# A change to a kernel

A Trainium2 kernel in raw Bass. Each change is traced through the code before it is run; then its result is given, and at the end why.

## The inputs

From the reference program:

~~~python
kernel_name = 'mk_metaformer_d1_conv_nchw512_r4_e4b340'
~~~

The reference program's inputs, by name, type and shape:

~~~text
x: float32 [16, 128, 32, 32]
L0_conv_Wq: float32 [8, 128, 16]
L0_conv_Wk: float32 [8, 128, 16]
L0_conv_Wv: float32 [8, 128, 16]
L0_conv_Wproj: float32 [128, 128]
L0_conv_bproj: float32 [128]
L0_ffn_w_gating: float32 [128, 16]
L0_ffn_w1: float32 [16, 128, 512]
L0_ffn_w2: float32 [16, 512, 128]
~~~

## The kernel

This version passes the check below. Parts that the changes do not touch are left out, as marked.

~~~python
from contextlib import ExitStack
import concourse.bass as bass
from concourse import mybir
FP32 = mybir.dt.float32
F32R = mybir.dt.float32r
BF16 = mybir.dt.bfloat16
I32 = mybir.dt.int32
ALU = mybir.AluOpType
ACT = mybir.ActivationFunctionType
AX = mybir.AxisListType
P = 128
B, C, T = 16, 128, 1024
H, D = 8, 16
HG = 4
G = H // HG
TB = T // P
HALF = T // 2
SCALE = 1.0 / float(D) ** 0.5
LN1_EPS, LN2_EPS = 1e-6, 1e-5
STAGES = G * 2
UNITS = TB * HG
SLOTS = STAGES * UNITS
LEAD = 45
MSLOT = 24
RING = 3
PRING = 16
NORMS = 14
BUSY = (3, 4, 5, 6, 7, 18, 19, 20, 21)
WEIGH_AT = [None] * UNITS
for _n in range(-1, UNITS // 4 - 1):
    WEIGH_AT[4 * _n + 6 if _n else 7] = _n
Q_PART = (0, 0, 1)
K_PART = (0, 1, 0)
STACK = 16 * len(Q_PART)
STACK_MOVES = 2 * len(Q_PART) * 2
MPARTS = 2
SIDES = 2
LAYERS = HG // SIDES
SIDE = P // SIDES
MROWS = MPARTS * HG
MAX_ROWS = SIDE - MPARTS
E = 16
HID = 512
HC = HID // P
CAP = T * 2 * 2 // E
GATE_EPS = 1e-9
REG = B * T + P
ROWW = C + 4
SKIP = 1 << 20
BLOCKS = 2 * B * T // P + E
XR = 8
WR = 4
WLEAD = 3
TAB_STEPS = 29
EARLY = 12
EARLY_BLOCKS = EARLY * 2 * T // P + E
EARLY_ROUND = EARLY_BLOCKS // XR + 1
ROUNDS = BLOCKS // XR
FULL_BLOCKS = (EARLY * 2 * T - E * (P - 1)) // P
LOAD_ROUND, TABLE_ROUND = 18, 19
assert XR * LOAD_ROUND <= FULL_BLOCKS and XR * TABLE_ROUND + WLEAD <= FULL_BLOCKS
QUARTER = E // 4
ROUTE_A, ROUTE_B = 23, 30
def wait(eng, sem, value):
    if isinstance(value, int) and value <= 0:
        return
    eng.wait_ge(sem, value)
def wait_apart(eng, passed, sem, value):
    wait(eng, sem, value)
    if not isinstance(value, int):
        eng.sem_inc(passed, 1)
def ring_free(n):
    return n - RING + 1 if n % SLOTS >= SLOTS % RING else n - SLOTS % RING + 1
def norms_before(b, s):
    return NORMS * b + (-4, 0, 3, 6, 10)[s + 1]
def metaformer(nc, x, wq, wk, wv, wproj, bproj, wgate, w1, w2, out):
    ctx = ExitStack()
    with ctx:
        def sb(name, shape, dt=FP32):
            return ctx.enter_context(nc.sbuf_tensor("sb_" + name, shape, dt))
        def sem(name):
            return ctx.enter_context(nc.semaphore(name))
        x_v = x.rearrange("b c h w -> b c (h w)")
        out_v = out.rearrange("b c h w -> b c (h w)")
        sorted_rows = nc.dram_tensor("sorted_rows", (E * REG + P, ROWW), FP32, kind="Internal").ap()
        expert_out = nc.dram_tensor("expert_out", (2 * B * T, C), FP32, kind="Internal").ap()
        w2_dram = nc.dram_tensor("w2_dram", (E, HID, C), FP32, kind="Internal").ap()
        table_dram = nc.dram_tensor("table_dram", (2, 3 * P), I32, kind="Internal").ap()
# ... lines 89 to 101 left out
        o_n = arena_c[:, 5 * T:6 * T].rearrange("p (s n d) -> p s n d", s=2, n=HALF // 32)
        at = 0
        def cut(n):
            nonlocal at
            at += n
            return arena_c[:, at - n:at]
        w1_blk = cut(WR * HID).rearrange("p (s h) -> p s h", s=WR)
        w2_blk = cut(WR * HID).rearrange("p (s h) -> p s h", s=WR)
# ... lines 110 to 129 left out
        o_rec = sb("o_rec", [P, HALF // 32])
        m_red = sb("m_red", [P, 2, UNITS])
        m_neg = sb("m_neg", [P, 2, HG * HG])
        m_parts_f = sb("m_parts", [P, HG, SIDES, MPARTS, LAYERS])
# ... lines 134 to 148 left out
        before = counts[:, 0:TB * 3 * E].rearrange("p (j m e) -> p j m e", j=TB, m=3)
# ... lines 150 to 182 left out
        banks = ctx.enter_context(nc.psum_tensor("banks", [P, 8, HALF], FP32))
        ps_score, ps_max = banks[:, 0:RING], banks[:, RING:2 * RING]
        ps_pv, misc = banks[:, 6], banks[:, 7]
        def misc_of(b):
            return banks[:, 4] if b == B - 1 else misc
        ps_h, ps_xt = banks[:, 0:2], banks[:, 6:8]
        ps_o = [banks[:, 2 + s % 2, s // 2 * P:(s // 2 + 1) * P] for s in range(WR)]
        def y_of(b, k):
            if b >= EARLY:
                return late_y[:, b - EARLY, k]
            if b % 2 == 0:
                return (tok, xt)[k][:, :, :]
            return v_rows if k == 0 else flat_rows[:, 0:T].rearrange("p (j d) -> p j d", j=TB)
        def o_of(b):
            if b >= EARLY:
                return x1_all[:, b, :]
            return res[:, :] if b % 2 == 0 else flat_rows[:, T:2 * T]
        def ps_y(b, half):
            return banks[:, 2 * (b % 2) + half, :] if b >= EARLY else banks[:, 4 + half, :]
        setup = sem("setup")
        key_rows = sem("key_rows")
# ... lines 204 to 283 left out
        SETUP = 19
        SETUP_IDENT = 2
        KEY_ROWS = 2 * SIDES
        WEIGHTS = (2 + 1 + H + 1 + 1) * 16
        STACKED = STACK_MOVES * 16
        block = ctx.enter_context(nc.Block())
        @block.sync
        def _(sp):
            def load_x(b):
                wait_apart(sp, sp_passed, xt_psum, 2 * b)
                sp.dma_start(x_in[:, :], x_v[b] if isinstance(b, int) else x_v[bass.ds(b, 1)].rearrange(
                    "a c t -> (a c) t")).then_inc(x_loaded, 16)
            def load_res(b):
                wait_apart(sp, sp_passed, x1_stored, 16 * b)
                wait_apart(sp, sp_passed, lg_psum, b)
                wait_apart(sp, sp_passed, tt_psum, 2 * b)
                sp.dma_start(res[:, :], x_v[b] if isinstance(b, int) else x_v[bass.ds(b, 1)].rearrange(
                    "a c t -> (a c) t")).then_inc(res_loaded, 16)
            def stack(b, g, l, moves, unit):
                for n, move in enumerate(moves):
                    o, r, s = move // (len(Q_PART) * SIDES), move // SIDES % len(Q_PART), move % SIDES
                    level = (Q_PART, K_PART)[o][r]
                    wait(sp, scores_ready, unit + n)
                    wait(sp, qk_parts, 8 * b + 4 * (o + 1))
                    to, of = SIDE * s + 16 * r, 64 * g + 32 * s + 16 * l
                    sp.dma_start(stacks_f[to:to + 16, o, g, l, :],
                                 parts[of:of + 16, o, level, :]).then_inc(stacked[g][l], 16)
            def load_m(b, s):
                g, half = s % STAGES // 2, s % 2
                wait_apart(sp, sp_passed, m_copied, STAGES * b + s + 1)
                for side in range(SIDES):
                    to = SIDE * side + MAX_ROWS
                    sp.dma_start(stacks_f[to:to + MPARTS, 0, g, :, half * HALF:(half + 1) * HALF],
                                 m_row[MPARTS * LAYERS * side:MPARTS * LAYERS * (side + 1), :]).then_inc(m_loaded, 16)
            def store_x1(b):
                wait_apart(sp, sp_passed, x1_ready, 2 * (b + 1))
                dst = x1_all[:, b, :] if isinstance(b, int) else x1_all[:, bass.ds(b, 1), :].rearrange(
                    "p a t -> p (a t)")
                sp.dma_start(dst, x1[:, :]).then_inc(x1_stored, 16)
# ... lines 323 to 339 left out
            def batch(b, first, last):
                at = SLOTS * b
                stack(b, 1, 0, every, at + 1)
                if not first:
                    store_x1(b - 1)
                stack(b, 1, 1, every[:9], at + 15)
                load_m(b, 1)
                stack(b, 1, 1, every[9:], at + 26)
                if not last and b + 2 < B:
                    load_x(b + 2)
                load_res(b)
                load_m(b, 2)
                if not last:
                    stack(b + 1, 0, 0, every, at + 65)
                    stack(b + 1, 0, 1, every[:9], at + 78)
                load_m(b, 3)
                if not last:
                    stack(b + 1, 0, 1, every[9:], at + 90)
                    load_m(b, 4)
            for b in range(B):
# ... lines 360 to 362 left out
            def load_w2(q):
                es = slice(QUARTER * q, QUARTER * (q + 1))
                sp.dma_start(w2_all[:, es], w2_rows[:, es]).then_inc(w2_loaded, 16)
            def load_w1(q):
                es = slice(QUARTER * q, QUARTER * (q + 1))
                sp.wait_ge(pv_done, 32 * (B - 1) + 29 + q)
                sp.dma_start(w1_all[:, es, :], w1_rows[:, es, :]).then_inc(w1_loaded, 16)
# ... lines 370 to 373 left out
            def load_table(i, cols):
                sp.wait_ge(tab_steps, TAB_STEPS * (i + 1))
                for n in range(2):
                    sp.dma_start(table_dram[n].rearrange("(p c) -> p c", p=P), blk_i[:, n, :]).then_inc(tab_out, 16)
                sp.wait_ge(tab_out, 32 * (i + 1))
                sp.dma_start(tables[i][:, :, 0:cols], table_dram[:, 0:cols].rearrange("(o n) b -> o n b", o=1)).then_inc(
                    tab_in, 16)
# ... lines 381 to 391 left out
            def pad_half(half):
                sp.reg_load(pad_regs, pad_place[0:1, half * E // 2:(half + 1) * E // 2])
                for reg in pad_regs:
                    row = sp.snap(reg, min_val=0, max_val=E * REG)
                    sp.dma_start(sorted_rows[bass.ds(row, P), :], pad_row[:, :]).then_inc(pads_written, 16)
            sp.wait_ge(tab_in, 16)
            sp.wait_ge(scattered, 256 * EARLY)
            def load_block(r, s, table):
                i = XR * r + s
                row = sp.value_load(table[0:1, 1, i:i + 1] if isinstance(i, int) else table[0:1, 1, bass.ds(i, 1)],
                                    min_val=0, max_val=E * REG)
                wait_apart(sp, sp_passed, y_scaled, i - XR + 1)
                wait_apart(sp, sp_passed, dest_copied, i - XR + 1)
                sp.dma_start(blk_in[:, s, :], sorted_rows[bass.ds(row, P), :]).then_inc(blk_loaded[s], 16)
            def load_y(b):
                if b < EARLY:
                    wait(sp, yt_psum, 2 * (b - 1))
                for k in range(2):
                    sp.dma_start(y_of(b, k), expert_out[k * B * T + b * T:k * B * T + (b + 1) * T, :].rearrange(
                        "(j p) d -> p j d", p=P)).then_inc(
                            y_loaded[b % 2] if b < EARLY else late_loaded[b - EARLY], 16)
            def store_out(b):
                wait(sp, out_ready, 2 * (b + 1))
                sp.dma_start(out_v[b], o_of(b)).then_inc(out_stored[b % 2], 16)
# ... lines 416 to 431 left out
            for r in range(EARLY_ROUND, ROUNDS):
                b = 2 * (r - EARLY_ROUND)
                for s in range(XR):
                    load_block(r, s, tables[1])
                    if s == 4 and b < EARLY:
                        for t in range(WR):
                            sp.wait_ge(y_stored[t], 16 * EARLY_BLOCKS // WR)
                        load_y(b)
                    if s == 5 and 0 < b <= EARLY:
                        store_out(b - 2)
                    if s == 7 and b < EARLY:
                        load_y(b + 1)
                    if s == 1 and b >= 4:
                        store_out(b - 3)
            store_out(EARLY - 1)
# ... lines 447 to 458 left out
        def _(gp):
            n = 0
            def step(inst):
                nonlocal n
                n += 1
                inst.then_inc(setup, 1)
            def eye(view, pattern, cm, base_, op, fill):
                gp.wait_ge(setup, n)
                step(nc.gpsimd.affine_select(out=view, in_=view, compare_op=op, fill=fill, base=base_,
                                             pattern=pattern, channel_multiplier=cm))
# ... lines 469 to 496 left out
            def ln_factors(b, which, eps, stats_done, done):
                wait_apart(gp, gp_passed, stats_done, 16 * (b + 1))
                nc.gpsimd.tensor_scalar(ln_var[:, which, :], mean_var[:, which, :, 1], 1.0, eps,
                                        ALU.mult, ALU.add).then_inc(done, 1)
                nc.gpsimd.tensor_scalar(neg_mean[:, which, :], mean_var[:, which, :, 0], -1.0, 0.0,
                                        ALU.mult, ALU.add).then_inc(done, 1)
                wait_apart(gp, gp_passed, done, 3 * b + 2)
                nc.gpsimd.tensor_tensor(out=rstd[:, which, :], in0=ln_var[:, which, :], in1=neg_half[:, :],
                                        op=ALU.pow).then_inc(done, 1)
                wait_apart(gp, gp_passed, done, 3 * b + 3)
            def normalise_x(b):
                ln_factors(b, 0, LN1_EPS, ln1_stats, ln1_scale)
                for j in range(TB):
                    nc.gpsimd.tensor_scalar(xt[:, j, :], xt[:, j, :], neg_mean[:, 0, j:j + 1], rstd[:, 0, j:j + 1],
                                            ALU.add, ALU.mult).then_inc(xt_normed, 1)
            def split_qk(b, i):
                o, half = i // 2, i % 2
                cols = slice(half * HALF, (half + 1) * HALF)
                wait_apart(gp, gp_passed, qk_copied, 4 * b + i + 1)
                nc.gpsimd.tensor_scalar(parts_r[:, o, 0, cols], parts[:, o, 1, cols], 1.0, 0.0, ALU.mult,
                                        ALU.add).then_inc(qk_parts, 1)
                wait_apart(gp, gp_passed, qk_parts, 8 * b + 2 * i + 1)
                nc.gpsimd.tensor_tensor(out=parts_r[:, o, 1, cols], in0=parts[:, o, 1, cols],
                                        in1=parts[:, o, 0, cols], op=ALU.subtract).then_inc(qk_parts, 1)
            def place_v(b, g):
                wait_apart(gp, gp_passed, v_copied, 2 * (b + 1))
                wait_apart(gp, gp_passed, pv_done, 32 * b - 32 + 16 * (g + 1))
                nc.gpsimd.tensor_scalar(v_pad[:, :, HG * g:HG * g + HG, 0:D], v_st[:, :, HG * g:HG * g + HG, :],
                                        1.0, 0.0, ALU.mult, ALU.add).then_inc(v_placed, 1)
            def add_bias(b):
                wait_apart(gp, gp_passed, res_loaded, 16 * (b + 1))
                r3 = res[:, :].rearrange("p (j c) -> p j c", j=TB)
                nc.gpsimd.tensor_tensor(out=r3, in0=r3, in1=bias[:, :].unsqueeze(1).to_broadcast([P, TB, C]),
                                        op=ALU.add).then_inc(res_ready, 1)
            def normalise_tokens(b):
                ln_factors(b, 1, LN2_EPS, ln2_stats, ln2_scale)
                wait_apart(gp, gp_passed, scattered, 256 * b)
                for j in range(TB):
                    yield
                    nc.gpsimd.tensor_scalar(rows[:, 0, j, 0:C], tok[:, j, :], neg_mean[:, 1, j:j + 1],
                                            rstd[:, 1, j:j + 1], ALU.add, ALU.mult).then_inc(rows_normed, 1)
            def fold(out, tile, op, step, after):
                n, src = E // 2, tile
                while n:
                    dst = folds[:, :, 0:n] if n > 1 else out.unsqueeze(2)
                    step(nc.gpsimd.tensor_tensor(out=dst, in0=src[:, :, 0:n], in1=src[:, :, n:2 * n], op=op))
                    src = folds
                    if n > 1:
                        yield
                        after()
                    n //= 2
            def place_rows(b):
                count = [0]
                def step(inst):
                    inst.then_inc(route_b, 1)
                    count[0] += 1
                def after():
                    wait_apart(gp, gp_passed, route_b, ROUTE_B * b + count[0])
                def over(t):
                    return t.unsqueeze(1).to_broadcast([P, TB, E])
# ... lines 557 to 591 left out
                yield
                after()
                for k, mask, start in ((0, m1, base), (1, m2s, base2)):
                    step(nc.gpsimd.tensor_tensor(out=tmp[:, :, :], in0=before[:, :, 2 * k, :], in1=over(start[:, :]),
                                                 op=ALU.add))
                    yield
                    after()
                    step(nc.gpsimd.tensor_tensor(out=tmp[:, :, :], in0=tmp[:, :, :], in1=mask, op=ALU.mult))
                    yield
                    after()
                    yield from fold(small[:, 8 + k, :], tmp, ALU.add, step, after)
                    yield
                    after()
                step(nc.gpsimd.tensor_tensor(out=base[:, :], in0=base2[:, :], in1=totals[:, 2, :], op=ALU.add))
                yield
                after()
                wait_apart(gp, gp_passed, routed_parts, 4 * (b + 1))
                nc.gpsimd.tensor_scalar(dest_f[:, :, :], dest_f[:, :, :], float(T), None,
                                        ALU.add).then_inc(dest_next, 1)
                nc.gpsimd.tensor_copy(place[:, :, :], small[:, 8:10, :]).then_inc(routed, 1)
                wait_apart(gp, gp_passed, dest_next, b + 1)
                assert count[0] == ROUTE_B, count
            def keep_counts():
                wait(gp, route_b, ROUTE_B * EARLY)
                nc.gpsimd.tensor_copy(early_base[:, :], base[:, :]).then_inc(early_counted, 1)
            def scatter(b, n, unit=None):
                k, j = n // TB, n % TB
                if n == 0:
                    wait(gp, routed, b + 1)
                    wait(gp, rows_copied, 2 * (b + 1))
                if unit is not None:
                    wait(gp, scores_ready, unit)
                nc.gpsimd.indirect_dma_start(
                    out=sorted_rows[:, :], out_offset=bass.IndirectOffsetOnAxis(ap=place[:, k, j:j + 1], axis=0),
                    in_=rows[:, k, j, :], in_offset=None).then_inc(scattered, 16)
            gp.wait_ge(weights_in, WEIGHTS)
            normalise_x(0)
            place_v(0, 0)
            def batch(b, first, last):
                at = SLOTS * b
                rest = range(8, 16) if b > 1 else range(0)
                for n in rest[:1]:
                    scatter(b - 2, n, at + 1)
                place_v(b, 1)
                for n in rest[1:5]:
                    scatter(b - 2, n, at + 4 * (n - 8) + 1)
                if not last:
                    normalise_x(b + 1)
                for n in rest[5:]:
                    scatter(b - 2, n, at + 4 * (n - 8) + 1)
                if not first:
                    for _ in normalise_tokens(b - 1):
                        pass
                if not last:
                    for i in range(4):
                        split_qk(b + 1, i)
                    place_v(b + 1, 0)
                add_bias(b)
                if not first:
                    for _ in place_rows(b - 1):
                        pass
                    if b == EARLY:
                        keep_counts()
                    for n in range(16 if last else 8):
                        scatter(b - 1, n, at + 96 + (2 if last else 4) * n)
            for b in range(B):
                batch(b, b == 0, b == B - 1)
            def scatter_y(r, s):
                wait_apart(gp, gp_passed, y_scaled, XR * r + s + 1)
                wait_apart(gp, gp_passed, dest_copied, XR * r + s + 1)
                nc.gpsimd.indirect_dma_start(
                    out=expert_out[:, :], out_offset=bass.IndirectOffsetOnAxis(ap=blk_dest[:, s % WR:s % WR + 1], axis=0),
                    in_=blk_y[:, s % WR, :], in_offset=None, bounds_check=2 * B * T - 1,
                    oob_is_err=False).then_inc(y_stored[s % WR], 16)
            normed = normalise_tokens(B - 1)
            placed = place_rows(B - 1)
            for i in range(15 * XR):
                scatter_y(i // XR, i % XR)
                if 14 <= i < 23:
                    next(normed, None)
                if 54 <= i < 85:
                    next(placed, None)
                if 86 <= i < 118 and i % 2 == 0:
                    scatter(B - 1, (i - 86) // 2)
            with gp.Fori(15, BLOCKS // XR) as r:
                for s in range(XR):
                    scatter_y(r, s)
        @block.scalar
        def _(act):
            def exp_unit(b, u):
                wait(act, scores_ready, SLOTS * b + u + 1)
                if u % 4 == 0:
                    wait(act, pv_done, 32 * b + (u - PRING) // 4 + 1)
                nc.scalar.activation(probs[:, u % PRING, :], ps_score[:, u % RING, :], ACT.Exp,
                                     scale=SCALE).then_inc(exp_done, 1)
            def copy_xt(b, half):
                wait(act, xt_psum, 2 * b + half + 1)
                wait(act, v_psum, 2 * b)
                nc.scalar.activation(xt[:, 4 * half:4 * half + 4, :],
                                     misc[:, :].rearrange("p (j c) -> p j c", j=4), ACT.Copy).then_inc(xt_copied, 1)
            def copy_qk(b, i):
                o, half = i // 2, i % 2
                wait(act, qk_psum, 4 * b + i + 1)
                if i == 0:
                    for g in range(G):
                        for l in range(LAYERS):
                            wait(act, stacked[g][l], STACKED * b)
                nc.scalar.activation(parts[:, o, 1, half * HALF:(half + 1) * HALF], misc[:, :],
                                     ACT.Copy).then_inc(qk_copied, 1)
            def copy_v(b, half):
                wait(act, v_psum, 2 * b + half + 1)
                wait(act, v_placed, 2 * b)
                nc.scalar.activation(v_st[:, 4 * half:4 * half + 4, :, :].rearrange("p j h d -> p j (h d)"),
                                     misc[:, :].rearrange("p (j n) -> p j n", j=4), ACT.Copy).then_inc(v_copied, 1)
            def copy_m(b, s):
                k = STAGES * b + s
                wait(act, m_psum, k + 1)
                wait(act, m_loaded, 16 * SIDES * k)
                nc.scalar.activation(m_row[0:MROWS, :], misc[0:MROWS, :], ACT.Copy).then_inc(m_copied, 1)
            def copy_tokens(b, half):
                wait(act, tt_psum, 2 * b + half + 1)
                wait(act, rows_normed, TB * b)
                nc.scalar.activation(tok[:, 4 * half:4 * half + 4, :],
                                     misc_of(b)[:, :].rearrange("p (j c) -> p j c", j=4), ACT.Copy).then_inc(tok_copied, 1)
            def gate_exponentials(b):
                wait(act, gate_shifted, b + 1)
                nc.scalar.activation(tmp[:, :, :], gat[:, :, :], ACT.Exp).then_inc(gate_exp, 1)
            def copy_rows(b, half):
                wait(act, rows_normed, TB * (b + 1))
                wait(act, scattered, 256 * b)
                js = slice(4 * half, 4 * half + 4)
                nc.scalar.activation(rows[:, 1, js, 0:C], rows[:, 0, js, 0:C], ACT.Copy).then_inc(rows_copied, 1)
            def copy_counts(b):
                wait(act, cs_psum, b + 1)
                wait(act, routed, b)
                nc.scalar.activation(counts[:, :], misc_of(b)[:, 0:TB * 3 * E + 3 * E], ACT.Copy).then_inc(cs_taken, 1)
            copy_xt(0, 0)
            copy_xt(0, 1)
            for i in range(4):
                copy_qk(0, i)
            copy_v(0, 0)
            copy_v(0, 1)
            copy_m(0, 0)
            def batch(b, first, last):
                for u in range(SLOTS):
                    exp_unit(b, u)
                    if not last:
                        if u == 2:
                            copy_xt(b + 1, 0)
                        if u == 6:
                            copy_xt(b + 1, 1)
                        if u == 33:
                            copy_qk(b + 1, 0)
                        if u == 42:
                            copy_qk(b + 1, 1)
                        if u == 45:
                            copy_qk(b + 1, 2)
                        if u == 49:
                            copy_qk(b + 1, 3)
                        if u == 52:
                            copy_v(b + 1, 0)
                        if u == 55:
                            copy_v(b + 1, 1)
                    if not first:
                        if u == 21:
                            copy_tokens(b - 1, 0)
                        if u == 23:
                            copy_tokens(b - 1, 1)
                        if u == 41:
                            gate_exponentials(b - 1)
                        if u in (74, 82):
                            copy_rows(b - 1, (u - 74) // 8)
                        if u == 78:
                            copy_counts(b - 1)
                    if u % UNITS == MSLOT + 1 and not (last and u > 96):
                        copy_m(b, u // UNITS + 1)
            batch(0, True, False)
            for b in range(1, B - 1):
                batch(b, False, False)
            batch(B - 1, False, True)
            def copy_block(r, s):
                i = XR * r + s
                wait(act, blk_tr, i + 1)
                wait(act, hid_psum, i - 1)
                nc.scalar.activation(blk_xt[:, s % 2, :], ps_xt[:, s % 2, 0:P], ACT.Copy).then_inc(blk_tr_copied, 1)
            def block_relu(r, s):
                i = XR * r + s
                wait(act, hid_psum, i + 1)
                wait(act, y_psum, i - 1)
                nc.scalar.activation(hid[:, s % 2, :], ps_h[:, s % 2, :], ACT.Relu).then_inc(hid_done, 1)
            def scale_y(r, s):
                i = XR * r + s
                wait(act, y_stored[s % WR], 16 * (XR // WR * r + s // WR))
                wait(act, y_psum, i + 1)
                nc.scalar.activation(blk_y[:, s % WR, :], ps_o[s % WR], ACT.Copy,
                                     scale=blk_in[:, s % XR, C + 1:C + 2]).then_inc(y_scaled, 1)
            copy_block(0, 0)
            for i in range(7 * XR):
                r, s = i // XR, i % XR
                copy_block(r, s + 1)
                block_relu(r, s)
                if i:
                    scale_y(r, s - 1)
                if i in (2, 5):
                    copy_tokens(B - 1, i // 5)
                if i == 22:
                    gate_exponentials(B - 1)
                if i in (28, 30):
                    copy_rows(B - 1, (i - 28) // 2)
                if i == 52:
                    copy_counts(B - 1)
            with act.Fori(7, ROUNDS - 1) as r:
                for s in range(XR):
# ... lines 805 to 814 left out
        def _(dve):
            def take_max(b, m):
                s, u = m // UNITS, m % UNITS
                side, kh, tl = u % SIDES, u // SIDES % 2, u // (2 * SIDES)
                at = (tl * SIDES + side) * 2 + kh
                wait(dve, max_ready, SLOTS * b + m + 1)
                nc.vector.tensor_reduce(out=m_red[:, s % 2, at:at + 1], in_=ps_max[:, m % SLOTS % RING, :], axis=AX.X,
                                        op=ALU.max).then_inc(max_taken, 1)
            def row_maxima(b, s):
                k = STAGES * b + s
                wait(dve, max_taken, UNITS * (k + 1))
                wait(dve, m_split, 2 * (k - 1))
                nc.vector.tensor_reduce(out=m_neg[:, s % 2, :],
                                        in_=m_red[:, s % 2, :].rearrange("p (n s) -> p n s", s=2),
                                        axis=AX.X, op=ALU.max, negate=True).then_inc(m_ready, 1)
            def split_m(b, s, step):
                k = STAGES * b + s
                neg = m_neg[:, s % 2, :].rearrange("p (l t s) -> p t s l", l=LAYERS, t=HG)
                wait(dve, m_split, 2 * k + step)
                if step == 0:
                    wait(dve, m_ready, k + 1)
                    wait(dve, m_psum, k)
                    nc.vector.tensor_copy(m_parts[:, :, :, 0, :], neg).then_inc(m_split, 1)
                if step == 1:
                    nc.vector.tensor_tensor(out=m_parts[:, :, :, 1, :], in0=neg, in1=m_parts_f[:, :, :, 0, :],
                                            op=ALU.subtract).then_inc(m_split, 1)
            def divide(b, s, step):
# ... lines 842 to 849 left out
                if step == 2:
                    nc.vector.tensor_tensor(out=o_n[:, half, :, D * g:D * (g + 1)], in0=o_t[:, :, 0:D],
                                            in1=o_rec[:, :].unsqueeze(2).to_broadcast([P, HALF // 32, D]),
                                            op=ALU.mult).then_inc(norm_steps, 1)
                if step == 3 and g == G - 1:
                    wait(dve, pj_psum, 2 * b if s >= 0 else 2 * (b - 1))
                    nc.vector.transpose(att[:, half * HALF:(half + 1) * HALF],
                                        o_n[:, half, :, :].rearrange("p n d -> p (n d)")).then_inc(norm_steps, 1)
            def norm_stats(b, which, copied, done, j):
                src = xt if which == 0 else tok
                wait(dve, copied, 2 * b + j // 4 + 1)
                nc.vector.bn_stats(stats[:, which, j, :], src[:, j, :]).then_inc(done, 1)
            def norm_means(b, which, done):
                wait_apart(dve, dve_passed, done, 16 * b + TB)
                for j in range(TB):
                    nc.vector.bn_aggr(mean_var[:, which, j, :], stats[:, which, j:j + 1, :]).then_inc(done, 1)
            def add_residual(b, half):
                cols = slice(half * HALF, (half + 1) * HALF)
                wait(dve, pj_psum, 2 * b + half + 1)
                wait(dve, res_ready, b + 1)
                nc.vector.tensor_tensor(out=x1[:, cols], in0=misc_of(b)[:, :], in1=res[:, cols],
                                        op=ALU.add).then_inc(x1_ready, 1)
            def wide(t, n=E):
                return t.unsqueeze(2).to_broadcast([P, TB, n])
            def choose(b):
                count = [0]
                def step(inst):
                    inst.then_inc(route_a, 1)
                    count[0] += 1
                def after():
                    wait(dve, route_a, ROUTE_A * b + count[0])
                m1, m2, m2s = (masks[:, :, i, :] for i in range(3))
                wait(dve, lg_psum, b + 1)
                wait(dve, ln2_scale, 3 * (b + 1))
                nc.vector.tensor_tensor(out=gat[:, :, :], in0=misc_of(b)[:, 0:TB * E].rearrange("p (j e) -> p j e", j=TB),
                                        in1=wide(rstd[:, 1, :]), op=ALU.mult).then_inc(lg_taken, 1)
                wait(dve, lg_taken, b + 1)
                step(nc.vector.tensor_reduce(out=small[:, 0, :], in_=gat[:, :, :], axis=AX.X, op=ALU.max))
                after()
                nc.vector.tensor_tensor(out=gat[:, :, :], in0=gat[:, :, :], in1=wide(small[:, 0, :]),
                                        op=ALU.subtract).then_inc(gate_shifted, 1)
            def choose_experts(b):
                count = [1]
                def step(inst):
                    inst.then_inc(route_a, 1)
                    count[0] += 1
                def after():
                    wait(dve, route_a, ROUTE_A * b + count[0])
# ... lines 898 to 960 left out
                def tab(inst):
                    tabs[0] += 1
                    inst.then_inc(tab_steps, 1)
                def after():
                    dve.wait_ge(tab_steps, tabs[0])
# ... lines 966 to 973 left out
                def three(t):
                    return t.unsqueeze(1).to_broadcast([P, 3, 3 * E])
# ... lines 976 to 1088 left out
                dve.wait_ge(qk_copied, i + 1)
                nc.vector.tensor_copy(parts_r[:, o, 0, cols], parts[:, o, 1, cols]).then_inc(qk_parts, 1)
                dve.wait_ge(qk_parts, 2 * i + 1)
                nc.vector.tensor_tensor(out=parts_r[:, o, 1, cols], in0=parts[:, o, 1, cols], in1=parts[:, o, 0, cols],
                                        op=ALU.subtract).then_inc(qk_parts, 1)
            for m in range(LEAD):
                take_max(0, m)
                if m == UNITS:
                    row_maxima(0, 0)
                if 0 < m - UNITS < 3:
                    split_m(0, 0, m - UNITS - 1)
            def batch(b, first, last):
                for u in range(SLOTS):
                    m = u + LEAD
                    if not (last and m >= SLOTS):
                        take_max(b, m)
                    if m % UNITS == 0 and not (last and m > SLOTS):
                        row_maxima(b, m // UNITS - 1)
                    if 0 < m % UNITS < 3 and not (last and m > SLOTS + 4):
                        split_m(b, m // UNITS - 1, m % UNITS - 1)
                    if 4 <= u % UNITS < 8 and not (first and u < UNITS):
                        divide(b, u // UNITS - 1, u % UNITS - 4)
                    if not last:
                        if 8 <= u < 16:
                            norm_stats(b + 1, 0, xt_copied, ln1_stats, u - 8)
                        if u == 17:
                            norm_means(b + 1, 0, ln1_stats)
                    if not first:
                        if u == 13:
                            add_residual(b - 1, 0)
                        if u == 17:
                            add_residual(b - 1, 1)
                        if 24 <= u < 32:
                            norm_stats(b - 1, 1, tok_copied, ln2_stats, u - 24)
                        if u == 32:
                            norm_means(b - 1, 1, ln2_stats)
                        if u == 38:
                            choose(b - 1)
                        if u == 44:
                            choice = choose_experts(b - 1)
                        if u >= 44 and u % UNITS not in BUSY:
                            next(choice, None)
                    if last and u == 88:
                        for _ in list_blocks(0, early_base):
                            pass
            batch(0, True, False)
            for b in range(1, B - 1):
                batch(b, False, False)
            batch(B - 1, False, True)
            for step in range(4):
                divide(B, -1, step)
            add_residual(B - 1, 0)
            add_residual(B - 1, 1)
            dve.wait_ge(tab_in, 16)
            dve.wait_ge(w1_loaded, 16 * 4)
            dve.wait_ge(w2_loaded, 16 * 4)
            dve.wait_ge(pj_psum, 2 * B)
            e_regs = [dve.alloc_register(f"expert{s}") for s in range(XR)]
            def experts_of(i, table):
                dve.reg_load(e_regs, table[0:1, 0, i:i + XR] if isinstance(i, int) else table[0:1, 0, bass.ds(i, XR)])
                return [dve.snap(reg, min_val=0, max_val=E - 1) for reg in e_regs]
            def copy_weights(i, s, e):
                wait(dve, hid_psum, i - WR + 1)
                nc.vector.tensor_copy(w1_blk[:, s % WR, :], w1_all[:, bass.ds(e, 1), :].rearrange(
                    "p a h -> p (a h)")).then_inc(w1_copied, 1)
                wait(dve, y_psum, i - WR + 1)
                nc.vector.tensor_copy(w2_blk[:, s % WR, :], w2_all[:, bass.ds(e, 1), :, :].rearrange(
                    "p a c d -> p (a c d)")).then_inc(w2_copied, 1)
            def copy_dest(r, s):
                wait(dve, y_stored[s % WR], 16 * (XR // WR * r + s // WR))
                wait(dve, blk_loaded[s], 16 * (r + 1))
                nc.vector.tensor_copy(blk_dest[:, s % WR:s % WR + 1], blk_in[:, s, C:C + 1].bitcast(I32)).then_inc(dest_copied, 1)
            def sum_y(b):
                if b < EARLY:
                    wait(dve, y_loaded[b % 2], 32 * (b // 2 + 1))
                else:
                    dve.wait_ge(late_loaded[b - EARLY], 32)
                nc.vector.tensor_tensor(out=y_of(b, 0), in0=y_of(b, 0), in1=y_of(b, 1),
                                        op=ALU.add).then_inc(y_summed, 1)
            def add_x1(b, half):
                if b < EARLY:
                    wait(dve, out_stored[b % 2], 16 * (b // 2))
                wait(dve, yt_psum, 2 * b + half + 1)
                cols = slice(half * HALF, (half + 1) * HALF)
                nc.vector.tensor_tensor(out=o_of(b)[:, cols], in0=ps_y(b, half), in1=x1_all[:, b, cols],
                                        op=ALU.add).then_inc(out_ready, 1)
            def blocks(r, count, table, images=None, piece=None):
                experts = experts_of(XR * r + WLEAD, table)
                for s in range(XR):
                    if s < count:
                        copy_weights(XR * r + s + WLEAD, s + WLEAD, experts[s])
                    copy_dest(r, s)
                    if piece is not None:
                        piece(XR * r + s)
                    if images is not None:
                        if s == 0:
                            sum_y(images)
# ... lines 1186 to 1222 left out
            for r in range(EARLY_ROUND, ROUNDS):
                b = 2 * (r - EARLY_ROUND)
                blocks(r, XR if r < ROUNDS - 1 else XR - WLEAD, tables[1], b if b < EARLY else None)
            sum_y(EARLY)
            for b in range(EARLY, B):
# ... lines 1228 to 1232 left out
        def _(pe):
            freed = [None]
            def misc_free(sem_, value):
                if freed[0] is not None:
                    pe.wait_ge(*freed[0])
                freed[0] = (sem_, value)
            def transpose_x(b, half):
                misc_free(xt_copied, 2 * b + half + 1)
                wait(pe, x_loaded, 16 * (b + 1))
                for j in range(4):
                    last = nc.tensor.transpose(misc[:, j * P:(j + 1) * P],
                                               x_in[:, (4 * half + j) * P:(4 * half + j + 1) * P], ident[:, :])
                last.then_inc(xt_psum, 1)
            def project_qk(b, i):
                o, half = i // 2, i % 2
                misc_free(qk_copied, 4 * b + i + 1)
                wait(pe, xt_normed, TB * (b + 1))
                nc.tensor.matmul(misc[:, :], wq_r[:, o, :], xt[:, 4 * half:4 * half + 4, :], start=True,
                                 stop=True).then_inc(qk_psum, 1)
            def project_v(b, half):
                misc_free(v_copied, 2 * b + half + 1)
                for j in range(4):
                    last = nc.tensor.matmul(misc[:, j * P:(j + 1) * P], xt[:, 4 * half + j, :], wv_sb[:, :, :],
                                            start=True, stop=True)
                last.then_inc(v_psum, 1)
            def max_unit(b, m):
                s, u = m // UNITS, m % UNITS
                bb = b + s // STAGES
                g, half = s % STAGES // 2, s % 2
                side, kh, t, l = u % SIDES, u // SIDES % 2, u // (2 * SIDES) % 4, u // (8 * SIDES)
                rows_of = slice(SIDE * side, SIDE * side + MAX_ROWS)
                if u % (8 * SIDES) == 0 and half == 0:
                    wait(pe, stacked[g][l], STACKED * (bb + 1))
                wait(pe, max_taken, SLOTS * b + ring_free(m))
# ... lines 1267 to 1270 left out
            def rows_of_maxima(b, s):
                k = STAGES * b + s
                misc_free(m_copied, k + 1)
                wait(pe, m_split, 2 * (k + 1))
                for t in range(4):
                    last = nc.tensor.transpose(misc[0:MROWS, t * P:(t + 1) * P],
                                               m_parts_f[:, t, :, :, :].rearrange("p s a l -> p (s a l)"), ident[:, :])
                last.then_inc(m_psum, 1)
            def score_unit(b, u):
                s = u // UNITS
                g, half = s // 2, s % 2
                i, h = u % UNITS // HG, u % HG
                l, side = h // SIDES, h % SIDES
                rows_of = slice(SIDE * side, SIDE * (side + 1))
                if u % UNITS == 0:
                    wait(pe, m_loaded, 16 * SIDES * (STAGES * b + s + 1))
                wait(pe, exp_done, SLOTS * b + ring_free(u))
                nc.tensor.matmul(ps_score[:, u % RING, :], ks[rows_of, g, l, i * P:(i + 1) * P],
                                 qs[rows_of, g, l, half * HALF:(half + 1) * HALF], start=True,
                                 stop=True).then_inc(scores_ready, 1)
# ... lines 1291 to 1303 left out
            def project_out(b, half):
                misc_free(x1_ready, 2 * b + half + 1)
                wait(pe, norm_steps, NORMS * (b + 1))
                for j in range(4):
                    last = nc.tensor.matmul(misc_of(b)[:, j * P:(j + 1) * P], att[:, (4 * half + j) * P:(4 * half + j + 1) * P],
                                            wp_sb[:, :], start=True, stop=True)
                last.then_inc(pj_psum, 1)
            def transpose_tokens(b, half):
                misc_free(tok_copied, 2 * b + half + 1)
                wait(pe, x1_ready, 2 * b + half + 1)
                for j in range(4):
                    last = nc.tensor.transpose(misc_of(b)[:, j * P:(j + 1) * P],
                                               x1[:, (4 * half + j) * P:(4 * half + j + 1) * P], ident[:, :])
                last.then_inc(tt_psum, 1)
            def logits(b):
                misc_free(lg_taken, b + 1)
                for j in range(TB):
                    last = nc.tensor.matmul(misc_of(b)[:, j * E:(j + 1) * E], x1[:, j * P:(j + 1) * P], wg_c[:, :],
                                            start=True, stop=True)
                last.then_inc(lg_psum, 1)
            def count_tokens(b):
                w = 3 * E
                misc_free(cs_taken, b + 1)
                wait(pe, masks_ready, b + 1)
                nc.tensor.matmul(misc_of(b)[:, 0:TB * w], tri_b[:, :], masks_b[:, :, :], start=True, stop=False)
                for d in range(1, TB):
                    nc.tensor.matmul(misc_of(b)[:, d * w:TB * w], ones_b[:, :], masks_b[:, 0:TB - d, :], start=False,
                                     stop=(d == TB - 1))
                for j in range(TB):
                    last = nc.tensor.matmul(misc_of(b)[:, TB * w:(TB + 1) * w], ones_b[:, :], masks_b[:, j, :],
                                            start=(j == 0), stop=(j == TB - 1))
                last.then_inc(cs_psum, 1)
# ... lines 1336 to 1347 left out
                max_unit(0, m)
                if m == 37:
                    rows_of_maxima(0, 0)
            def batch(b, first, last):
                freed[0] = (m_copied, STAGES * b + 1)
                for u in range(SLOTS):
                    if not (last and u + LEAD >= SLOTS):
                        max_unit(b, u + LEAD)
                    score_unit(b, u)
                    n = WEIGH_AT[u % UNITS]
                    if n is not None and not (first and u // UNITS * 8 + n < 0):
                        weigh(b, u // UNITS * 8 + n)
                    if not last:
                        if u == 1:
                            transpose_x(b + 1, 0)
                        if u == 5:
                            transpose_x(b + 1, 1)
                        if u == 33:
                            project_qk(b + 1, 0)
                        if u == 41:
                            project_qk(b + 1, 1)
                        if u == 44:
                            project_qk(b + 1, 2)
                        if u == 48:
                            project_qk(b + 1, 3)
                        if u == 51:
                            project_v(b + 1, 0)
                        if u == 54:
                            project_v(b + 1, 1)
                    if not first:
                        if u == 13:
                            project_out(b - 1, 0)
                        if u == 17:
                            project_out(b - 1, 1)
                        if u == 20:
                            transpose_tokens(b - 1, 0)
                        if u == 22:
                            transpose_tokens(b - 1, 1)
                        if u == 36:
                            logits(b - 1)
                        if u == 77:
                            count_tokens(b - 1)
                    if u % UNITS == MSLOT and not (last and u > 96):
                        rows_of_maxima(b, u // UNITS + 1)
            batch(0, True, False)
            for b in range(1, B - 1):
                batch(b, False, False)
            batch(B - 1, False, True)
            weigh(B, -1)
            pe.wait_ge(max_taken, SLOTS * B)
            project_out(B - 1, 0)
            project_out(B - 1, 1)
            def transpose_block(r, s):
                i = XR * r + s
                wait(pe, blk_loaded[s % XR], 16 * (r + s // XR + 1))
                wait(pe, blk_tr_copied, i - 1)
                nc.tensor.transpose(ps_xt[:, s % 2, 0:P], blk_in[:, s % XR, 0:C], ident[:, :]).then_inc(blk_tr, 1)
            def hidden(r, s):
                i = XR * r + s
                wait(pe, blk_tr_copied, i + 1)
                wait(pe, w1_copied, i + 1)
                wait(pe, hid_done, i - 1)
                for c in range(HC):
                    last = nc.tensor.matmul(ps_h[:, s % 2, c * P:(c + 1) * P], w1_blk[:, s % WR, c * P:(c + 1) * P],
                                            blk_xt[:, s % 2, :], start=True, stop=True)
                last.then_inc(hid_psum, 1)
            def outputs(i, s):
                wait(pe, hid_done, i + 1)
                wait(pe, w2_copied, i + 1)
                wait(pe, y_scaled, i - WR + 1)
                for c in range(HC):
                    last = nc.tensor.matmul(ps_o[s % WR], hid[:, s % 2, c * P:(c + 1) * P],
                                            w2_blk[:, s % WR, c * P:(c + 1) * P], start=(c == 0), stop=(c == HC - 1))
                last.then_inc(y_psum, 1)
            def block_steps(r, s, first, last):
                if not last:
                    transpose_block(r, s + 1)
                hidden(r, s)
                if not first:
                    outputs(XR * r + s - 1, s - 1)
            def transpose_y(b):
                wait(pe, y_summed, b + 1)
                for half in range(2):
                    if b >= EARLY:
                        wait(pe, out_ready, 2 * b - 4 + half + 1 if b > EARLY + 1 else 2 * EARLY)
                    else:
                        wait(pe, out_ready, 2 * b - 2 + half + 1)
                    for j in range(TB // 2):
                        last = nc.tensor.transpose(ps_y(b, half)[:, j * P:(j + 1) * P],
                                                   y_of(b, 0)[:, TB // 2 * half + j, :], ident[:, :])
                    last.then_inc(yt_psum, 1)
# ... lines 1439 to 1451 left out
            for r in range(EARLY_ROUND, ROUNDS):
                b = 2 * (r - EARLY_ROUND)
                for s in range(XR):
                    block_steps(r, s, False, r == ROUNDS - 1 and s == XR - 1)
                    if s in (3, 6) and b < EARLY:
                        transpose_y(b + s // 4)
            outputs(BLOCKS - 1, XR - 1)
# ... lines 1459 to 1462 left out
_INS = ['x', 'L0_conv_Wq', 'L0_conv_Wk', 'L0_conv_Wv', 'L0_conv_Wproj', 'L0_conv_bproj', 'L0_ffn_w_gating',
        'L0_ffn_w1', 'L0_ffn_w2']
_OUTS = [((16, 128, 32, 32), 'float32')]
def kernel(**inputs):
# ... lines 1467 to 1472 left out
    for name in _INS:
        a = _np.ascontiguousarray(inputs[name])
        arrays[f"in_{name}_dram"] = a
        args.append(nc.dram_tensor(f"in_{name}_dram", a.shape, _mybir.dt.from_np(a.dtype), kind="ExternalInput").ap())
    for i, (shape, dtype) in enumerate(_OUTS):
        dt = _mybir.dt.from_np(_np.dtype(dtype))
        args.append(nc.dram_tensor(f"out_{i}_dram", shape, dt, kind="ExternalOutput").ap())
# ... lines 1480 to 1484 left out
~~~

## The check

Each version is built for the chip and then run in the instruction-level simulator with its race detector on. The run must end, and the outputs must be finite and agree with the reference within bounds. A version can fail by a data race, a semaphore race, a deadlock, NaN or inf, wrong values, a read of memory that it has not written, or a refusal by the build. The simulator fills memory that was never written with NaN and refuses most reads of bytes that still belong to an earlier tile.

## Change 1, to the kernel above

~~~diff
--- before.py
+++ after.py
@@ -629,16 +629,16 @@
             place_v(0, 0)
             def batch(b, first, last):
                 at = SLOTS * b
-                rest = range(8, 16) if b > 1 else range(0)
+                rest = range(7, 16) if b > 1 else range(0)
                 for n in rest[:1]:
                     scatter(b - 2, n, at + 1)
                 place_v(b, 1)
                 for n in rest[1:5]:
-                    scatter(b - 2, n, at + 4 * (n - 8) + 1)
+                    scatter(b - 2, n, at + 3 * (n - 7) + 1)
                 if not last:
                     normalise_x(b + 1)
                 for n in rest[5:]:
-                    scatter(b - 2, n, at + 4 * (n - 8) + 1)
+                    scatter(b - 2, n, at + 3 * (n - 7) + 1)
                 if not first:
                     for _ in normalise_tokens(b - 1):
                         pass
@@ -652,8 +652,8 @@
                         pass
                     if b == EARLY:
                         keep_counts()
-                    for n in range(16 if last else 8):
-                        scatter(b - 1, n, at + 96 + (2 if last else 4) * n)
+                    for n in range(16 if last else 7):
+                        scatter(b - 1, n, at + (96 if last else 108) + (2 if last else 3) * n)
             for b in range(B):
                 batch(b, b == 0, b == B - 1)
             def scatter_y(r, s):
@@ -761,7 +761,7 @@
                             gate_exponentials(b - 1)
                         if u in (74, 82):
                             copy_rows(b - 1, (u - 74) // 8)
-                        if u == 78:
+                        if u == (78 if last else 89):
                             copy_counts(b - 1)
                     if u % UNITS == MSLOT + 1 and not (last and u > 96):
                         copy_m(b, u // UNITS + 1)
@@ -1126,7 +1126,7 @@
                             choose(b - 1)
                         if u == 44:
                             choice = choose_experts(b - 1)
-                        if u >= 44 and u % UNITS not in BUSY:
+                        if u >= 44 and (u % 3 or last) and u % UNITS not in BUSY:
                             next(choice, None)
                     if last and u == 88:
                         for _ in list_blocks(0, early_base):
@@ -1385,7 +1385,7 @@
                             transpose_tokens(b - 1, 1)
                         if u == 36:
                             logits(b - 1)
-                        if u == 77:
+                        if u == (77 if last else 88):
                             count_tokens(b - 1)
                     if u % UNITS == MSLOT and not (last and u > 96):
                         rows_of_maxima(b, u // UNITS + 1)
~~~

### Trace

1. The diff, hunk by hunk.
- GpSimd `batch`: `rest` becomes `range(7, 16)`, and the `unit` argument becomes `at + 3 * (n - 7) + 1`. This touches `rows`, `place`, `sorted_rows`, `scattered` and waits on `scores_ready`.
- GpSimd tail of `batch`: `range(16 if last else 7)` with start 108 and pitch 3 when not last. Same buffers.
- ACT: `copy_counts(b - 1)` moves from u 78 to u 89 except in the last batch. It reads `misc`, writes `counts`, waits on `cs_psum` and `routed`, and increments `cs_taken`.
- DVE: `next(choice, None)` is skipped where u % 3 is 0, except in the last batch. It touches the masks, `route_a`, `masks_ready`.
- PE: `count_tokens(b - 1)` moves from u 77 to u 88 except in the last batch. It writes bank 7 (`misc`) and touches the `freed` chain.

2. Constants. TB = 1024/128 = 8, UNITS = 8 * 4 = 32, STAGES = 4, SLOTS = 128, MSLOT = 24, LEAD = 45. So `u % UNITS == MSLOT` holds at u 24, 56, 88, 120, and ACT's `u % UNITS == MSLOT + 1` at 25, 57, 89, 121.

3. Scatter coverage. For token batch t, batch t+1 now issues n 0..6 (seven), and batch t+2 issues `range(7, 16)` (nine), which makes 16. For t = B-2 = 14, batch 15 is last and issues `range(16)`. It also issues the nine for t = 13, whose first seven came from batch 14, not last. The slices `rest[:1]`, `rest[1:5]`, `rest[5:]` cover 1 + 4 + 4 = 9. For b of 0 or 1, `rest` is empty, and token batch 0 is finished by b = 2. So `scattered` still gains 256 per batch, as `wait_apart(gp, gp_passed, scattered, 256 * b)` expects.

4. Scatter units. The first-part units are at+1, at+4, ..., at+25 (n = 15), all within the batch. The tail units for n 0..6 are at+108, ..., at+126, below at+128. Each value is reached as PE issues scores in that batch, provided PE runs on. `n == 0` keeps its waits on `routed` and `rows_copied`.

5. DVE pace. Does `masks_ready` arrive while PE stands at `count_tokens`? PE at u 88 has issued `max_unit` up to m = 133, so DVE can complete its iteration 88 and stops at `take_max` m = 134. Steps available from 44 through 88: 44, 46, 47, 49 (4); eight among 54..66; six among 72..81; 86 and 88 (2). That is 20, against 25 through u 77 before. Inside `choose_experts` the position of the increment of `masks_ready` is left out, so this point stays unresolved and carries no weight in what follows.

6. PE at u 88, first at b = 1 (not first, not last). In printed order the body is `max_unit(1, 133)`, `score_unit(1, 88)`, any `weigh`, then the `not first` branch, where `count_tokens(0)` now runs, and then, in the same trip, `if u % UNITS == MSLOT and not (last and u > 96): rows_of_maxima(b, u // UNITS + 1)`. Since 88 % 32 = 24, `rows_of_maxima(1, 3)` follows directly. Before the change, 77 and 88 were eleven trips apart.

7. The `freed` chain there. Before `count_tokens(0)` the last misc user is `rows_of_maxima(1, 2)` at u 56, which leaves `(m_copied, 7)`. It is met by `copy_m(1, 2)` at ACT u 57. So `misc_free(cs_taken, b + 1)` waits on that and stores `(cs_taken, 1)`. Then `rows_of_maxima` calls `misc_free(m_copied, k + 1)`, which does `pe.wait_ge(*freed[0])`, that is `cs_taken >= 1`, before anything else of that call or of u 89 is issued by PE.

8. Who makes `cs_taken` reach 1? The only increment is `.then_inc(cs_taken, 1)` in `copy_counts`, which ACT reaches for b - 1 = 0 at u 89 of batch 1. The ACT trip begins with `exp_unit(b, u)`, whose first line is `wait(act, scores_ready, SLOTS * b + u + 1)` = 128 + 90 = 218.

9. What is `scores_ready` at that moment? `score_unit` adds one per unit. PE has issued 128 in batch 0 and units 0..88 in batch 1, a total of 128 + 89 = 217. Unit 89, the 218th, sits in PE's trip u = 89, behind the wait on `cs_taken`. ACT therefore halts at 218 while PE halts at `cs_taken >= 1`.

10. Could either stream go round? Each engine has its own instruction stream, as the Trainium skill's big-picture page says, and engines meet only through semaphores. It lets TensorE pull weight loads ahead, but matmuls start and complete in program order. Unit 89's matmul comes after the stalled wait, so no reordering frees it. Nor can ACT take `copy_counts` before `exp_unit(1, 89)`: the ScalarE queue is strict FIFO. The wait is a true cycle.

11. Do neighbouring pairs of misc uses share the shape? Transposes at u 20, 22 with copies at 21, 23 leave PE a trip between producer and next user: when PE waits at u 22 it has already issued score 21, so ACT can pass `exp_unit` 21 and copy. At u 24 the preceding copy is at 23, likewise reachable. Only the pair at u 88 lacks the intervening unit, because the matching copy stands one trip later than the blocked PE trip.

12. The last batch keeps 77 and 78, with `rows_of_maxima` at 88, so it does not have the cycle. It is never reached, since batch 1 stalls. Up to that stall no shortened scatter stream has begun: the tail units of batch 1 start at 128 + 108 = 236, above 217.

13. Weighing. The scatter counts close. The `masks_ready` pace is undecided from the printed lines, and could only stall the same place earlier. The cycle PE `cs_taken >= 1` against ACT `scores_ready >= 218` holds on every schedule, at b = 1, u 88/89, and precedes anything else altered that could go wrong. The forecast is a hang.

Verdict before the run: it deadlocks (chance of passing: 3 in 100).

### Result

The version deadlocked.

~~~text
DeadlockException: Deadlock detected!
simulate(): machine quiescent with 13 timeline(s) still parked — deadlock:
  Core 0: PE waits for ACT, ACT waits for PE.
  The program has branches, so an instruction said to be still to come may never run.
  Core 0: PE is stuck at I-26283 (EventSemaphore, just before kernel.py:1276): cs_taken (Sem151) is 0 and must be >= 1. ACT I-8667 (Activation, kernel.py:727) would add 1, but comes 1 instruction after I-8665, where ACT is stuck; 15 more instructions would add to it.
  Core 0: ACT is stuck at I-8665 (Activation, kernel.py:685): scores_ready (Sem130) is 217 and must be >= 218. PE I-26291 (Matmult, kernel.py:1288) would add 1, but comes 6 instructions after I-26283,
~~~

## Trying a fix

Steps 6 to 9 found this cycle: PE at I-26283, the wait in `rows_of_maxima(1, 3)`, sees `cs_taken` 0; ACT at I-8665 is `exp_unit(1, 89)`, with `scores_ready` 217 against 218. The repair must place `copy_counts` before that activation, so ACT trip 88.

~~~diff
--- before.py
+++ after.py
@@ -762,5 +762,5 @@
                         if u in (74, 82):
                             copy_rows(b - 1, (u - 74) // 8)
-                        if u == (78 if last else 89):
+                        if u == (78 if last else 88):
                             copy_counts(b - 1)
                     if u % UNITS == MSLOT + 1 and not (last and u > 96):
~~~

ACT trip 88 needs 217 scores, which PE has issued before `count_tokens`; the copy then raises `cs_taken`. PE's stop inside `rows_of_maxima` shows that `masks_ready` had arrived in batch 1. What remains open is whether the thinned `next(choice, None)` calls finish the left-out steps of `choose_experts` within a batch, and whether the moved scatters meet later waits. Roughly 41 calls for `ROUTE_A` of 23 make that likely. Chance of passing: 80 in 100.

The patched version passed the check.

The run confirms that the one moved line ends the cycle and that all batches finish; on a chip the patched version was not run. It cures the fault, and gives up only one trip of the copy's delay. "must place `copy_counts` before that activation" is too strong: `count_tokens` at 89 with the copy at 90 also breaks the cycle by the printed order, untried. The forecast guessed at left-out lines of `choose_experts`.

## Why change 1 failed

The copy that frees a bank must be reachable on ACT with the scores that PE has issued before its next `misc_free`. This follows from the code's semaphore counts and each engine's order; the Trainium skill gives ScalarE a strict FIFO and TensorE matmuls program order. Before the change, 77 and 78 left PE ten more trips, 78 to 87, before the `rows_of_maxima` trip. A chip would hang too (not run).

The trace in hindsight. The forecast of a hang was right, and steps 6 to 9 decided it. The counts recompute: 20 choice steps through 88, 25 before through 77, `(m_copied, 7)` from u 56, tail scatters from 236. Step 5 set aside the left-out lines of `choose_experts`; the failing run settles it for batch 1, since PE had passed `count_tokens` and its wait on `masks_ready`. The shortened scatter stream had not begun by that stall, so the failing run shows nothing of it. The patched version keeps it, with its coverage of 7 + 9 = 16 and the `u % 3` pace, and passes through all batches.

To carry over. When a producer and its copy are moved to other trips of interleaved engine loops, find the next user of the same bank: the copy must be reachable with the work the producer's engine has issued before that user's wait.
